# A change to a kernel

A Trainium2 kernel in raw Bass. Each change is traced through the code before it is run; then its result is given, and at the end why.

## The inputs

From the reference program:

~~~python
kernel_name = 'mk_recurrent_d1_jaxref_r4_8a3611'
~~~

The reference program's inputs, by name, type and shape:

~~~text
L0_attn_x: float32 [1, 4096, 256]
L0_attn_time_decay: float32 [256]
L0_attn_time_first: float32 [256]
L0_attn_time_mix_k: float32 [1, 1, 256]
L0_attn_time_mix_v: float32 [1, 1, 256]
L0_attn_time_mix_r: float32 [1, 1, 256]
L0_attn_Wk: float32 [256, 256]
L0_attn_Wv: float32 [256, 256]
L0_attn_Wr: float32 [256, 256]
L0_attn_Wo: float32 [256, 256]
L0_ffn_cn_w1: float32 [256, 256]
L0_ffn_cn_b1: float32 [256]
L0_ffn_cn_w2: float32 [256, 128]
L0_ffn_cn_b2: float32 [128]
L0_ffn_cn_w3: float32 [128, 64]
L0_ffn_cn_b3: float32 [64]
L0_ffn_cn_w4: float32 [64, 1]
L0_ffn_cn_b4: float32 [1]
L0_ffn_gc_w1: float32 [256, 128]
L0_ffn_gc_b1: float32 [128]
L0_ffn_gc_w2: float32 [128, 64]
L0_ffn_gc_b2: float32 [64]
L0_ffn_gc_w3: float32 [64, 1]
L0_ffn_gc_b3: float32 [1]
L0_ffn_adaptive_range: float32 [1]
~~~

## The kernel

This version passes the check below.

~~~python
from contextlib import ExitStack
import concourse.bass as bass
from concourse import mybir
F32 = mybir.dt.float32
ALU = mybir.AluOpType
ACT = mybir.ActivationFunctionType
AX_X = mybir.AxisListType.X
P = 128
EXP_LN_SET = "natural_log_exp_and_others"
LN_EPS = 1e-5
NEG_INF = -1e38
BASE_COUPLING = 0.1
CYCLES = 3
AHEAD = CYCLES
NET_LAG = (-AHEAD, 0, 1)
MIX_LAG = -1
WKV_LAG = 0
Y_LAG = 1
OUT_LAG = 2
TANH_RING = AHEAD + 1
DECAY, FIRST, MIX, CN_B1, CN_B2, CN_B3, CN_B4, GC_B1, GC_B2, GC_B3, RANGE, SIGN, NVEC = (
    0, 2, 4, 10, 12, 13, 14, 15, 16, 17, 18, 19, 20)
class Slot:
    def __init__(self, tiles, base, reg=None):
        self.tiles, self.base, self.reg = tiles, base, reg
    def live(self, lag):
        return 0 <= self.base - lag < self.tiles
    def count(self, lag, per_tile, k=0):
        const = per_tile * (self.base - lag) + k
        if self.reg is None:
            return max(0, min(const, per_tile * self.tiles))
        assert const > 0
        return self.reg * per_tile + const
    def round(self, chain, per_round, k=0):
        const = per_round * (self.base - max(NET_LAG[chain], 0) + 1) + k
        return const if self.reg is None else self.reg * per_round + const
    def tile(self, lag):
        return self.base - lag if self.reg is None else self.reg + (self.base - lag)
def rwkv_coupled_ffn(nc, x, vec, wk_t, wv_t, wr_t, wo_t, cn_w1, cn_w2, cn_w3, cn_w4, gc_w1, gc_w2, gc_w3, out):
    T, C = x.shape
    M = C // P
    TN = 512
    NT = T // TN
    SUB = TN // P
    D2 = cn_w2.shape[1]
    D3 = cn_w3.shape[1]
    SLOTS = NT + OUT_LAG
    LOOPS = ((OUT_LAG + 1, NT - AHEAD), (NT - AHEAD, NT + MIX_LAG))
    assert M == 2 and D2 == P and D3 == 64 and SUB * C == 2 * TN
    x_tiles = x.rearrange("(g s p) c -> g p s c", s=SUB, p=P)
    out_tiles = out.rearrange("(g s p) c -> g p s c", s=SUB, p=P)
    with ExitStack() as ctx:
        def sb(name, *shape):
            return ctx.enter_context(nc.sbuf_tensor(name, [P, *shape], F32))
        def sem(name):
            return ctx.enter_context(nc.semaphore(name))
        vecs = sb("vecs", NVEC)
        w_kvr = sb("w_kvr", 3, M, C)
        w_o = sb("w_o", M, C)
        w_c1 = sb("w_c1", M, C)
        w_c2 = sb("w_c2", M, D2)
        w_c3 = sb("w_c3", D3)
        w_c4 = sb("w_c4", P)
        w_g1 = sb("w_g1", M, D2)
        w_g2 = sb("w_g2", D3)
        w_g3 = sb("w_g3", P)
        ident = sb("ident", P)
        decay_pos = sb("decay_pos", M)
        decay = sb("decay", M)
        neg_first = sb("neg_first", M)
        half_b4 = sb("half_b4", 1)
        half_g3 = sb("half_g3", 1)
        beta = sb("beta", 1)
        alpha = sb("alpha", 1)
        range_sign = sb("range_sign", 1)
        base_sign = sb("base_sign", 1)
        stats = sb("stats", NT, SUB, 6)
        meanvar = sb("meanvar", NT, SUB, 2)
        var_eps = sb("var_eps", NT, SUB)
        power = sb("power", SUB)
        rstd = sb("rstd", NT, SUB)
        shift = sb("shift", NT, SUB)
        tile_sums = sb("tile_sums", M, NT)
        ctx_sum = sb("ctx_sum", M)
        ctx_mean = sb("ctx_mean", M)
        g_h1 = sb("g_h1", 1)
        g_h2 = sb("g_h2", 1)
        g_tanh = sb("g_tanh", 1)
        xt = sb("xt", M, 1 + T)
        diff = sb("diff", M, TN)
        mixed = sb("mixed", 3, M, TN)
        kv = sb("kv", 2, M, TN)
        r_tanh = sb("r_tanh", M, TN)
        rel = sb("rel", M, TN)
        ex = sb("ex", 4, M, TN)
        STATE_Y, TOKEN_Y, STATE_W, TOKEN_W = range(4)
        opq = sb("opq", 3, M, 1 + TN)
        b2v = sb("b2v", M, TN)
        den = sb("den", M, TN)
        num = sb("num", M, TN)
        rec = sb("rec", M, TN)
        y = sb("y", M, TN)
        num_r = sb("num_r", M, TN)
        h1 = [sb(f"h1_{c}", M, TN) for c in range(CYCLES)]
        h2 = [sb(f"h2_{c}", TN) for c in range(CYCLES)]
        h3 = [sb(f"h3_{c}", TN) for c in range(CYCLES)]
        tanh_0 = sb("tanh_0", TANH_RING, TN)
        tanh_c = [None] + [sb(f"tanh_{c}", TN) for c in range(1, CYCLES)]
        coup = [sb(f"coup_{c}", TN) for c in range(CYCLES)]
        turned = [b2v, sb("turned", M, TN)]
        state = [sb(f"state_{c}", M, TN) for c in range(CYCLES)]
        o_tanh = sb("o_tanh", SUB, C)
        gate = sb("gate", SUB, C)
        resid = sb("resid", SUB, C)
        XS = 4
        x_stage = ex[:, :, :, :].rearrange("p a m t -> p a (m t)").rearrange("p a (s c) -> p a s c", c=C)
        xn_stage = kv[:, :, :, :].rearrange("p a m t -> p a (m t)").rearrange("p a (s c) -> p a s c", c=C)
        ps = ctx.enter_context(nc.psum_tensor("ps", [P, 8, TN], F32))
        KVR_BANK = 2 * CYCLES
        GLOBAL_BANK = 2
        tok = ps[:, KVR_BANK:KVR_BANK + 2, :].rearrange("p b t -> p (b t)").rearrange("p (s c) -> p s c", c=C)
        s_vec = sem("vec_loaded")
        s_wc = sem("coupling_weights_loaded")
        s_wg = sem("global_weights_loaded")
        s_wt = sem("rwkv_weights_loaded")
        s_x = [sem(f"x_loaded_{i}") for i in range(XS)]
        s_zero = sem("ident_zeroed")
        s_ident = sem("ident_ready")
        s_init = sem("carries_ready")
        s_decay = sem("decay_ready")
        s_const = sem("constants_ready")
        s_power = sem("power_ready")
        s_stat = sem("stats_done")
        s_mv = sem("meanvar_done")
        s_ve = sem("variance_plus_eps_done")
        s_rstd = sem("rstd_done")
        s_shift = sem("shift_done")
        s_xn_v = sem("xn_vector_done")
        s_xn_s = sem("xn_scalar_done")
        s_xn_p = sem("xn_pool_done")
        s_xt = sem("xt_transposed")
        s_xe = sem("xt_stored")
        s_sum = sem("context_summed")
        s_mean = sem("context_mean_done")
        s_gp = sem("global_layer_done")
        s_ga = sem("global_act_done")
        s_alpha = sem("alpha_ready")
        s_diff = sem("diff_done")
        s_mix = sem("mix_done")
        s_kvr = sem("kvr_done")
        s_kv = sem("kv_stored")
        s_r = sem("r_stored")
        s_rt = sem("r_tanh_done")
        s_o = sem("o_scanned")
        s_rel = sem("rel_done")
        s_relu = sem("output_exponents_done")
        s_arg = sem("state_exponents_done")
        s_ex = sem("exps_done")
        s_b2v = sem("b2v_done")
        s_q = sem("q_scanned")
        s_p = sem("p_scanned")
        s_aq = sem("aq_done")
        s_ap = sem("ap_done")
        s_den = sem("den_done")
        s_bv = sem("bv_done")
        s_num = sem("num_done")
        s_numr = sem("num_times_r_done")
        s_carry = sem("carry_done")
        s_ln = sem("ln_done")
        s_rec = sem("rec_done")
        s_y = sem("y_done")
        s_h1 = [sem(f"h1_pre_{c}") for c in range(CYCLES)]
        s_h2 = [sem(f"h2_pre_{c}") for c in range(CYCLES)]
        s_h3 = [sem(f"h3_pre_{c}") for c in range(CYCLES)]
        s_lg = [sem(f"logit_{c}") for c in range(CYCLES)]
        s_g1 = [sem(f"h1_done_{c}") for c in range(CYCLES)]
        s_g2 = [sem(f"h2_done_{c}") for c in range(CYCLES)]
        s_g3 = [sem(f"h3_done_{c}") for c in range(CYCLES)]
        s_th = [sem(f"tanh_done_{c}") for c in range(CYCLES)]
        s_cs = [sem(f"coupling_done_{c}") for c in range(CYCLES)]
        s_mul = [sem(f"turn_done_{c}") for c in range(CYCLES)]
        s_st = [sem(f"state_done_{c}") for c in range(CYCLES)]
        s_tp = sem("out_transposed")
        s_ot = sem("o_tanh_done")
        s_gate = sem("gate_done")
        s_proj = sem("out_projected")
        s_z = sem("gated_done")
        s_xr = sem("residual_loaded")
        s_add = sem("sum_done")
        s_out = sem("out_stored")
        def last_round(chain, per_round, k):
            assert chain == 1
            return per_round * (NT + 1) + k
        def run_slots(eng, slot_body, drain=None):
            for j in range(LOOPS[0][0]):
                slot_body(Slot(NT, j))
            for first, end in LOOPS:
                with eng.Fori(0, end - first) as i:
                    slot_body(Slot(NT, first, i))
            if drain:
                drain(*(Slot(NT, j) for j in range(LOOPS[-1][1], SLOTS)))
            else:
                for j in range(LOOPS[-1][1], SLOTS):
                    slot_body(Slot(NT, j))
        def xt_cols(slot, lag, first=1):
            if slot.reg is None:
                at = (slot.base - lag) * TN + first
                return xt[:, :, at:at + TN]
            return xt[:, :, bass.ds(slot.reg * TN + ((slot.base - lag) * TN + first), TN)]
        def tanh_of(s, lag):
            if s.reg is None:
                return tanh_0[:, s.tile(lag) % TANH_RING, :]
            return tanh_0[:, :, :].rearrange("p r t -> p (r t)")[
                :, bass.ds((s.tile(lag) % TANH_RING) * TN, TN)]
        def turned_tile(s):
            if s.live(NET_LAG[0]):
                return tok
            return ps[:, 0:2, :].rearrange("p b t -> p (b t)").rearrange("p (s c) -> p s c", c=C)
        def prologue_cols(t):
            return xt[:, :, 1 + t * TN:1 + (t + 1) * TN]
        def source(slot, cycle, lag):
            return xt_cols(slot, lag) if cycle == 0 else state[cycle - 1][:, :, :]
        MIX_AFTER = 2
        PROLOGUE_NET = {1: [(0, 0)], 2: [(0, 1)], 3: [(0, 2)], 4: [(1, 0)], 5: [(1, 1)], 6: [(1, 2)],
                        7: [(2, 0), (2, 1), (2, 2)]}
        block = ctx.enter_context(nc.Block())
        @block.sync
        def _(sp):
            def rows(w):
                return w.rearrange("(k p) n -> p k n", p=P)
            def load_x(g):
                if g >= XS:
                    sp.wait_ge(s_xn_v, g - XS + 1)
                    sp.wait_ge(s_xn_s, 2 * (g - XS + 1))
                    sp.wait_ge(s_xn_p, g - XS + 1)
                sp.dma_start(x_stage[:, g % XS, :, :], x_tiles[g]).then_inc(s_x[g % XS], 16)
            def load_w(dst, src, loaded):
                sp.dma_start(dst, src).then_inc(loaded, 16)
            load_x(0)
            sp.dma_start(vecs[:, :], vec).then_inc(s_vec, 16)
            load_x(1)
            load_w(w_c1[:, :, :], rows(cn_w1), s_wc)
            load_x(2)
            load_w(w_c2[:, :, :], rows(cn_w2), s_wc)
            load_x(3)
            load_w(w_c3[:, :], cn_w3, s_wc)
            load_w(w_c4[0:D3, :], cn_w4, s_wc)
            load_x(4)
            load_w(w_g1[:, :, :], rows(gc_w1), s_wg)
            load_w(w_g2[:, :], gc_w2, s_wg)
            load_w(w_g3[0:D3, :], gc_w3, s_wg)
            load_x(5)
            for i, w in enumerate((wk_t, wv_t, wr_t)):
                load_w(w_kvr[:, i, :, :], rows(w), s_wt)
            load_x(6)
            load_w(w_o[:, :, :], rows(wo_t), s_wt)
            load_x(7)
            def slot_body(s):
                if s.live(OUT_LAG):
                    sp.wait_ge(s_out, s.count(OUT_LAG, 16))
                    sp.dma_start(resid[:, :, :], x_tiles[s.tile(OUT_LAG)]).then_inc(s_xr, 16)
                    if s.live(OUT_LAG - 1):
                        sp.wait_ge(s_add, s.count(OUT_LAG, 1, 1))
                        sp.dma_start(out_tiles[s.tile(OUT_LAG)], resid[:, :, :]).then_inc(s_out, 16)
                    else:
                        for h in range(2):
                            sp.wait_ge(s_add, NT + h)
                            sp.dma_start(out_tiles[NT - 1, :, 2 * h:2 * h + 2, :],
                                         resid[:, 2 * h:2 * h + 2, :]).then_inc(s_out, 16)
            run_slots(sp, slot_body)
            sp.wait_ge(s_out, 16 * (NT + 1))
        @block.gpsimd
        def _(pool):
            nc.gpsimd.memset(ident[:, :], 0.0).then_inc(s_zero, 1)
            pool.wait_ge(s_zero, 1)
            nc.gpsimd.affine_select(out=ident[:, :], in_=ident[:, :], compare_op=ALU.not_equal, fill=1.0,
                                    base=0, pattern=[[-1, P]], channel_multiplier=1).then_inc(s_ident, 1)
            nc.gpsimd.memset(xt[:, :, 0:1], 0.0).then_inc(s_init, 1)
            nc.gpsimd.memset(opq[:, 0, :, 0:1], NEG_INF).then_inc(s_init, 1)
            nc.gpsimd.memset(opq[:, 1:3, :, 0:1], 0.0).then_inc(s_init, 1)
            pool.wait_ge(s_init, 3)
            nc.gpsimd.memset(power[:, :], -0.5).then_inc(s_power, 1)
            pool.wait_ge(s_power, 1)
            def inverse_std(g):
                pool.wait_ge(s_mv, SUB * (g + 1))
                nc.gpsimd.tensor_scalar(var_eps[:, g, :], meanvar[:, g, :, 1], 1.0, LN_EPS, ALU.mult,
                                        ALU.add).then_inc(s_ve, 1)
                pool.wait_ge(s_ve, g + 1)
                nc.gpsimd.tensor_tensor(rstd[:, g, :], var_eps[:, g, :], power[:, :], ALU.pow).then_inc(s_rstd, 1)
            def difference(s):
                if s.live(MIX_LAG):
                    pool.wait_ge(s_mix, s.count(MIX_LAG, 3 * M))
                    nc.gpsimd.tensor_tensor(diff[:, :, :], xt_cols(s, MIX_LAG), xt_cols(s, MIX_LAG, 0),
                                            ALU.subtract).then_inc(s_diff, 1)
            inverse_std(0)
            for g in range(NT):
                if g + 1 < NT:
                    inverse_std(g + 1)
                pool.wait_ge(s_shift, g + 1)
                if g >= 2:
                    pool.wait_ge(s_xt, M * (g - 1))
                nc.gpsimd.tensor_scalar(xn_stage[:, g % 2, 1, :], x_stage[:, g % XS, 1, :], rstd[:, g, 1:2],
                                        shift[:, g, 1:2], ALU.mult, ALU.add).then_inc(s_xn_p, 1)
                if g == MIX_AFTER:
                    pool.wait_ge(s_xe, M)
                    difference(Slot(NT, MIX_LAG))
            pool.wait_ge(s_xe, M * NT)
            def slot_body(s):
                difference(s)
                if s.live(OUT_LAG) and s.live(OUT_LAG - 1):
                    pool.wait_ge(s_xr, s.count(OUT_LAG, 16, 16))
                    pool.wait_ge(s_z, s.count(OUT_LAG, 2, 2))
                    nc.gpsimd.tensor_tensor(resid[:, :, :], gate[:, :, :], resid[:, :, :],
                                            ALU.add).then_inc(s_add, 1)
            run_slots(pool, slot_body)
        @block.scalar
        def _(act):
            act.wait_ge(s_vec, 16)
            nc.scalar.activation(decay_pos[:, :], vecs[:, DECAY:DECAY + M], ACT.Exp).then_inc(s_decay, 1)
            act.wait_ge(s_const, 7)
            def gelu1(c, round_start):
                for m in range(M):
                    act.wait_ge(s_h1[c], round_start(c, M, m + 1))
                    nc.scalar.activation(h1[c][:, m, :], ps[:, 2 * c + m, :], ACT.Gelu,
                                         bias=vecs[:, CN_B1 + m:CN_B1 + m + 1]).then_inc(s_g1[c], 1)
            def gelu2(c, round_start):
                act.wait_ge(s_h2[c], round_start(c, 1, 1))
                nc.scalar.activation(h2[c][:, :], ps[:, 2 * c, :], ACT.Gelu,
                                     bias=vecs[:, CN_B2:CN_B2 + 1]).then_inc(s_g2[c], 1)
            def gelu3(c, round_start):
                act.wait_ge(s_h3[c], round_start(c, 1, 1))
                nc.scalar.activation(h3[c][0:D3, :], ps[0:D3, 2 * c + 1, :], ACT.Gelu,
                                     bias=vecs[0:D3, CN_B3:CN_B3 + 1]).then_inc(s_g3[c], 1)
            def tanh_logit(c, round_start, dst):
                act.wait_ge(s_lg[c], round_start(c, 1, 1))
                nc.scalar.activation(dst, ps[:, 2 * c, :], ACT.Tanh, scale=0.5,
                                     bias=half_b4[:, :]).then_inc(s_th[c], 1)
            def prologue_round(c, per_round, k):
                return k
            def normalise(g):
                act.wait_ge(s_shift, g + 1)
                if g >= 2:
                    act.wait_ge(s_xt, M * (g - 1))
                for k in range(SUB // 2, SUB):
                    nc.scalar.activation(xn_stage[:, g % 2, k, :], x_stage[:, g % XS, k, :], ACT.Identity,
                                         bias=shift[:, g, k:k + 1], scale=rstd[:, g, k:k + 1]
                                         ).then_inc(s_xn_s, 1)
            def store_xt(g):
                for m in range(M):
                    act.wait_ge(s_xt, M * g + m + 1)
                    nc.scalar.activation(xt[:, m, 1 + g * TN:1 + (g + 1) * TN], ps[:, KVR_BANK + m, :],
                                         ACT.Identity, accum_out=tile_sums[:, m, g:g + 1]).then_inc(s_xe, 1)
            nc.scalar.preload_act_table(ACT.Gelu)
            normalise(0)
            for g in range(NT):
                if g + 1 < NT:
                    normalise(g + 1)
                store_xt(g)
                for layer, t in PROLOGUE_NET.get(g, ()):
                    (gelu1, gelu2, gelu3)[layer](t, prologue_round)
            def store_k(s, m):
                act.wait_ge(s_kvr, s.count(WKV_LAG, 6, m + 1))
                act.wait_ge(s_rel, s.count(WKV_LAG, 1))
                nc.scalar.copy(kv[:, 0, m, :], ps[:, KVR_BANK + m, :]).then_inc(s_kv, 1)
            act.wait_ge(s_gp, 1)
            nc.scalar.activation(g_h1[:, :], ps[:, GLOBAL_BANK, 0:1], ACT.Gelu,
                                 bias=vecs[:, GC_B1:GC_B1 + 1]).then_inc(s_ga, 1)
            tanh_logit(0, prologue_round, tanh_0[:, 0, :])
            act.wait_ge(s_gp, 2)
            nc.scalar.activation(g_h2[0:D3, :], ps[0:D3, GLOBAL_BANK, 1:2], ACT.Gelu,
                                 bias=vecs[0:D3, GC_B2:GC_B2 + 1]).then_inc(s_ga, 1)
            tanh_logit(2, prologue_round, tanh_0[:, 2, :])
            act.wait_ge(s_gp, 3)
            nc.scalar.activation(g_tanh[:, :], ps[:, GLOBAL_BANK, 2:3], ACT.Tanh, scale=0.5,
                                 bias=half_g3[:, :]).then_inc(s_ga, 1)
            store_k(Slot(NT, 0), 0)
            store_k(Slot(NT, 0), 1)
            tanh_logit(1, prologue_round, tanh_0[:, 1, :])
            act.wait_ge(s_alpha, 2)
            for c in range(1, CYCLES):
                act.wait_ge(s_th[c], 1)
            def coupling(s, c):
                lag = max(NET_LAG[c], 0)
                if s.live(lag):
                    if c == 0:
                        act.wait_ge(s_th[0], max(1, s.base - AHEAD + 2) + (0 if s.reg is None else s.reg))
                        th = tanh_of(s, 0)
                    elif s.reg is None and s.tile(lag) == NT - 1 and c == 2:
                        act.wait_ge(s_th[1], last_round(1, 1, 1))
                        th = tanh_c[1][:, :]
                    else:
                        act.wait_ge(s_th[c], s.round(c, 1, 1))
                        th = tanh_c[c][:, :]
                    act.wait_ge(s_mul[c], s.count(lag, 1))
                    nc.scalar.activation(coup[c][:, :], th, ACT.Identity, scale=beta[:, :],
                                         bias=alpha[:, :]).then_inc(s_cs[c], 1)
            def store_v(s, m):
                if s.live(WKV_LAG):
                    act.wait_ge(s_kvr, s.count(WKV_LAG, 6, M + m + 1))
                    act.wait_ge(s_bv, s.count(WKV_LAG, 1))
                    nc.scalar.copy(kv[:, 1, m, :], ps[:, KVR_BANK + m, :]).then_inc(s_kv, 1)
            def log_den(s):
                if s.live(Y_LAG):
                    act.wait_ge(s_den, s.count(Y_LAG, 1, 1))
                    act.wait_ge(s_y, s.count(Y_LAG, 1))
                    nc.scalar.activation(rec[:, :, :], den[:, :, :], ACT.Ln).then_inc(s_ln, 1)
            def reciprocal(s):
                if s.live(Y_LAG):
                    act.wait_ge(s_ln, s.count(Y_LAG, 1, 1))
                    nc.scalar.activation(rec[:, :, :], rec[:, :, :], ACT.Exp, scale=-1.0).then_inc(s_rec, 1)
            def output_exponents(s):
                if s.live(WKV_LAG):
                    act.wait_ge(s_rel, s.count(WKV_LAG, 1, 1))
                    for m in range(M):
                        nc.scalar.activation(ex[:, STATE_Y, m, :], rel[:, m, :], ACT.Relu, scale=-1.0,
                                             bias=vecs[:, FIRST + m:FIRST + m + 1]).then_inc(s_relu, 1)
                        nc.scalar.activation(ex[:, TOKEN_Y, m, :], rel[:, m, :], ACT.Relu,
                                             bias=neg_first[:, m:m + 1]).then_inc(s_relu, 1)
            def store_r(s):
                if s.live(WKV_LAG):
                    for m in range(M):
                        act.wait_ge(s_kvr, s.count(WKV_LAG, 6, 2 * M + m + 1))
                        act.wait_ge(s_numr, s.count(WKV_LAG, 1))
                        nc.scalar.copy(r_tanh[:, m, :], ps[:, KVR_BANK + m, :]).then_inc(s_r, 1)
            def exponentials(s):
                if s.live(WKV_LAG):
                    for i, (kind, scale) in enumerate(((STATE_W, 1.0), (TOKEN_W, -1.0))):
                        act.wait_ge(s_arg, s.count(WKV_LAG, 2 * M, M * (i + 1)))
                        nc.scalar.activation(ex[:, kind, :, :], ex[:, kind, :, :], ACT.Exp,
                                             scale=scale).then_inc(s_ex, 1)
                    act.wait_ge(s_relu, s.count(WKV_LAG, 2 * M, 2 * M))
                    nc.scalar.activation(ex[:, 0:2, :, :], ex[:, 0:2, :, :], ACT.Exp, scale=-1.0).then_inc(s_ex, 1)
            def tanh_r(s):
                if s.live(WKV_LAG):
                    act.wait_ge(s_r, s.count(WKV_LAG, M, M))
                    nc.scalar.activation(r_tanh[:, :, :], r_tanh[:, :, :], ACT.Tanh, scale=0.5).then_inc(s_rt, 1)
            def tanh_out(s):
                if s.live(OUT_LAG):
                    for h in range(2):
                        act.wait_ge(s_tp, s.count(OUT_LAG, 2, h + 1))
                        act.wait_ge(s_gate, s.count(OUT_LAG, 2))
                        nc.scalar.activation(o_tanh[:, 2 * h:2 * h + 2, :], turned_tile(s)[:, 2 * h:2 * h + 2, :],
                                             ACT.Tanh, scale=0.5).then_inc(s_ot, 1)
            def exp_session(s):
                if s.live(WKV_LAG) or s.live(Y_LAG):
                    nc.scalar.preload_act_table_set(EXP_LN_SET)
                    log_den(s)
                    store_v(s, 0)
                    reciprocal(s)
                    store_v(s, 1)
                    output_exponents(s)
                    store_r(s)
                    exponentials(s)
                    nc.scalar.preload_act_table(ACT.Gelu)
            def slot_body(s):
                nets = [c for c in (2, 1, 0) if s.live(NET_LAG[c])]
                if s.base > 0:
                    for m in range(M):
                        store_k(s, m)
                coupling(s, 0)
                exp_session(s)
                tanh_r(s)
                for c in (2, 0):
                    if c in nets:
                        gelu1(c, s.round)
                tanh_out(s)
                if 1 in nets:
                    gelu1(1, s.round)
                for layer in (gelu2, gelu3):
                    for c in nets:
                        layer(c, s.round)
                for c in nets:
                    tanh_logit(c, s.round, tanh_of(s, NET_LAG[0]) if c == 0 else tanh_c[c][:, :])
                for c in (2, 1):
                    coupling(s, c)
            def drain(a, b, c):
                for m in range(M):
                    store_k(a, m)
                coupling(a, 0)
                exp_session(a)
                gelu1(1, a.round)
                gelu1(2, a.round)
                tanh_out(a)
                gelu2(1, a.round)
                tanh_r(a)
                gelu2(2, a.round)
                gelu3(1, a.round)
                tanh_logit(1, a.round, tanh_c[1][:, :])
                coupling(a, 1)
                gelu3(2, a.round)
                tanh_logit(2, a.round, tanh_c[2][:, :])
                coupling(a, 2)
                nc.scalar.preload_act_table_set(EXP_LN_SET)
                log_den(b)
                reciprocal(b)
                nc.scalar.preload_act_table(ACT.Gelu)
                gelu1(1, last_round)
                gelu2(1, last_round)
                tanh_out(b)
                gelu3(1, last_round)
                tanh_logit(1, last_round, tanh_c[1][:, :])
                coupling(b, 2)
                tanh_out(c)
            run_slots(act, slot_body, drain)
        @block.vector
        def _(dve):
            V = nc.vector
            dve.wait_ge(s_vec, 16)
            V.tensor_scalar(neg_first[:, :], vecs[:, FIRST:FIRST + M], -1.0, None, ALU.mult).then_inc(s_const, 1)
            V.tensor_scalar(half_b4[:, :], vecs[:, CN_B4:CN_B4 + 1], 0.5, None, ALU.mult).then_inc(s_const, 1)
            V.tensor_scalar(half_g3[:, :], vecs[:, GC_B3:GC_B3 + 1], 0.5, None, ALU.mult).then_inc(s_const, 1)
            V.tensor_tensor(range_sign[:, :], vecs[:, RANGE:RANGE + 1], vecs[:, SIGN:SIGN + 1],
                            ALU.mult).then_inc(s_const, 1)
            V.tensor_scalar(base_sign[:, :], vecs[:, SIGN:SIGN + 1], BASE_COUPLING, None,
                            ALU.mult).then_inc(s_const, 1)
            dve.wait_ge(s_const, 4)
            V.tensor_scalar(beta[:, :], range_sign[:, :], 0.3, None, ALU.mult).then_inc(s_const, 1)
            dve.wait_ge(s_decay, 1)
            V.tensor_scalar(decay[:, :], decay_pos[:, :], -1.0, None, ALU.mult).then_inc(s_const, 1)
            def tile_stats(g):
                dve.wait_ge(s_x[g % XS], 16 * (g // XS + 1))
                for k in range(SUB):
                    V.bn_stats(stats[:, g, k, :], x_stage[:, g % XS, k, :]).then_inc(s_stat, 1)
                for k in range(SUB):
                    dve.wait_ge(s_stat, SUB * g + k + 1)
                    V.bn_aggr(meanvar[:, g, k, :], stats[:, g, k, :]).then_inc(s_mv, 1)
            def tile_shift(g):
                dve.wait_ge(s_rstd, g + 1)
                V.scalar_tensor_tensor(out=shift[:, g, :], in0=meanvar[:, g, :, 0], scalar=-1.0,
                                       in1=rstd[:, g, :], op0=ALU.mult, op1=ALU.mult).then_inc(s_shift, 1)
            def mix(s):
                if s.live(MIX_LAG):
                    prev = xt_cols(s, MIX_LAG, 0)
                    dve.wait_ge(s_diff, s.count(MIX_LAG, 1, 1))
                    for w in range(3):
                        dve.wait_ge(s_kvr, max(0, s.count(MIX_LAG, 6, 2 * w - 4)) if s.reg is None else
                                    s.count(MIX_LAG, 6, 2 * w - 4))
                        for m in range(M):
                            V.scalar_tensor_tensor(out=mixed[:, w, m, :], in0=diff[:, m, :],
                                                   scalar=vecs[:, MIX + M * w + m:MIX + M * w + m + 1],
                                                   in1=prev[:, m, :], op0=ALU.mult, op1=ALU.add
                                                   ).then_inc(s_mix, 1)
            tile_stats(0)
            tile_stats(1)
            tile_shift(0)
            for g in range(NT):
                if g + 2 < NT:
                    tile_stats(g + 2)
                if g + 1 < NT:
                    tile_shift(g + 1)
                if g >= 2:
                    dve.wait_ge(s_xt, M * (g - 1))
                V.tensor_scalar(xn_stage[:, g % 2, 0, :], x_stage[:, g % XS, 0, :], meanvar[:, g, 0, 0:1],
                                rstd[:, g, 0:1], ALU.subtract, ALU.mult).then_inc(s_xn_v, 1)
                if g == MIX_AFTER:
                    mix(Slot(NT, MIX_LAG))
            dve.wait_ge(s_wt, 16 * 4)
            V.tensor_scalar(w_o[:, :, :], w_o[:, :, :], 0.25, None, ALU.mult).then_inc(s_const, 1)
            dve.wait_ge(s_xe, M * NT)
            V.tensor_reduce(ctx_sum[:, :], tile_sums[:, :, :], AX_X, ALU.add).then_inc(s_sum, 1)
            dve.wait_ge(s_sum, 1)
            V.tensor_scalar(ctx_mean[:, :], ctx_sum[:, :], 1.0 / T, None, ALU.mult).then_inc(s_mean, 1)
            dve.wait_ge(s_ga, 3)
            V.tensor_tensor(alpha[:, :], range_sign[:, :], g_tanh[:, :], ALU.mult).then_inc(s_alpha, 1)
            dve.wait_ge(s_alpha, 1)
            V.scalar_tensor_tensor(out=alpha[:, :], in0=alpha[:, :], scalar=0.7, in1=base_sign[:, :],
                                   op0=ALU.mult, op1=ALU.add).then_inc(s_alpha, 1)
            def update(s, c):
                lag = c
                if s.live(lag):
                    last = s.reg is None and s.tile(lag) == NT - 1
                    src = h1[0][:, :, :] if last and c == 2 else source(s, c, lag)
                    dst = h1[0] if last and c == 1 else state[c]
                    dve.wait_ge(s_cs[c], s.count(lag, 1, 1))
                    if c:
                        dve.wait_ge(s_st[c - 1], s.count(lag, M, M))
                    if c == 0 and s.live(OUT_LAG):
                        dve.wait_ge(s_st[2], s.count(OUT_LAG, M, M))
                    tu = turned[c % 2]
                    V.tensor_tensor(tu[:, :, :], coup[c][:, :].unsqueeze(1).to_broadcast([P, M, TN]), src,
                                    ALU.mult).then_inc(s_mul[c], 1)
                    dve.wait_ge(s_mul[c], s.count(lag, 1, 1))
                    if dst is h1[0]:
                        dve.wait_ge(s_h2[0], NT - AHEAD + 1)
                    elif c + 1 < CYCLES:
                        dve.wait_ge(s_h1[c + 1], s.count(lag, M, M))
                        if s.live(lag + 1):
                            dve.wait_ge(s_st[c + 1], s.count(lag + 1, M, M))
                    else:
                        dve.wait_ge(s_tp, s.count(lag, 2))
                    V.tensor_tensor(dst[:, 0, :], src[:, 0, :], tu[:, 1, :], ALU.add).then_inc(s_st[c], 1)
                    V.tensor_tensor(dst[:, 1, :], src[:, 1, :], tu[:, 0, :], ALU.subtract).then_inc(s_st[c], 1)
            O, PN, Q = 0, 1, 2
            def maxima(s):
                if s.live(WKV_LAG):
                    for m in range(M):
                        dve.wait_ge(s_kv, s.count(WKV_LAG, 2 * M, m + 1))
                        dve.wait_ge(s_carry, s.count(WKV_LAG, 1))
                        V.tensor_tensor_scan(opq[:, O, m, 1:1 + TN], decay[:, m:m + 1].to_broadcast([P, TN]),
                                             kv[:, 0, m, :], opq[:, O, m, 0:1], ALU.add, ALU.max).then_inc(s_o, 1)
            def exponents(s):
                if s.live(WKV_LAG):
                    dve.wait_ge(s_o, s.count(WKV_LAG, M, M))
                    dve.wait_ge(s_relu, s.count(WKV_LAG, 2 * M))
                    V.tensor_tensor(rel[:, :, :], opq[:, O, :, 0:TN], kv[:, 0, :, :],
                                    ALU.subtract).then_inc(s_rel, 1)
                    dve.wait_ge(s_rel, s.count(WKV_LAG, 1, 1))
                    for kind, op in ((STATE_W, ALU.min), (TOKEN_W, ALU.max)):
                        for m in range(M):
                            V.tensor_scalar(ex[:, kind, m, :], rel[:, m, :], decay[:, m:m + 1], 0.0, ALU.add,
                                            op).then_inc(s_arg, 1)
            def recurrences(s):
                if s.live(WKV_LAG):
                    dve.wait_ge(s_ex, s.count(WKV_LAG, 3, 2))
                    dve.wait_ge(s_st[0], s.count(0, M, M))
                    dve.wait_ge(s_kv, s.count(WKV_LAG, 2 * M, 2 * M))
                    V.tensor_tensor(b2v[:, :, :], ex[:, TOKEN_W, :, :], kv[:, 1, :, :], ALU.mult).then_inc(s_b2v, 1)
                    for m in range(M):
                        V.tensor_tensor_scan(opq[:, Q, m, 1:1 + TN], ex[:, STATE_W, m, :], ex[:, TOKEN_W, m, :],
                                             opq[:, Q, m, 0:1], ALU.mult, ALU.add).then_inc(s_q, 1)
                    dve.wait_ge(s_b2v, s.count(WKV_LAG, 1, 1))
                    for m in range(M):
                        V.tensor_tensor_scan(opq[:, PN, m, 1:1 + TN], ex[:, STATE_W, m, :], b2v[:, m, :],
                                             opq[:, PN, m, 0:1], ALU.mult, ALU.add).then_inc(s_p, 1)
            def gate_state(s):
                if s.live(OUT_LAG):
                    dve.wait_ge(s_add, s.count(OUT_LAG, 1))
                    for h in range(2):
                        dve.wait_ge(s_ot, s.count(OUT_LAG, 2, h + 1))
                        V.scalar_tensor_tensor(out=gate[:, 2 * h:2 * h + 2, :], in0=o_tanh[:, 2 * h:2 * h + 2, :],
                                               scalar=1.0, in1=turned_tile(s)[:, 2 * h:2 * h + 2, :], op0=ALU.add,
                                               op1=ALU.mult).then_inc(s_gate, 1)
            def denominator(s):
                if s.live(WKV_LAG):
                    dve.wait_ge(s_ex, s.count(WKV_LAG, 3, 3))
                    dve.wait_ge(s_q, s.count(WKV_LAG, M, M))
                    dve.wait_ge(s_ln, s.count(WKV_LAG, 1))
                    V.tensor_tensor(den[:, :, :], ex[:, STATE_Y, :, :], opq[:, Q, :, 0:TN],
                                    ALU.mult).then_inc(s_aq, 1)
                    dve.wait_ge(s_p, s.count(WKV_LAG, M, M))
                    dve.wait_ge(s_numr, s.count(WKV_LAG, 1))
                    V.tensor_tensor(num[:, :, :], ex[:, STATE_Y, :, :], opq[:, PN, :, 0:TN],
                                    ALU.mult).then_inc(s_ap, 1)
                    dve.wait_ge(s_aq, s.count(WKV_LAG, 1, 1))
                    V.tensor_tensor(den[:, :, :], ex[:, TOKEN_Y, :, :], den[:, :, :], ALU.add).then_inc(s_den, 1)
            def numerator(s):
                if s.live(WKV_LAG):
                    V.tensor_tensor(b2v[:, :, :], ex[:, TOKEN_Y, :, :], kv[:, 1, :, :], ALU.mult).then_inc(s_bv, 1)
                    dve.wait_ge(s_ap, s.count(WKV_LAG, 1, 1))
                    V.tensor_copy(opq[:, :, :, 0:1], opq[:, :, :, TN:TN + 1]).then_inc(s_carry, 1)
                    dve.wait_ge(s_bv, s.count(WKV_LAG, 1, 1))
                    V.tensor_tensor(num[:, :, :], num[:, :, :], b2v[:, :, :], ALU.add).then_inc(s_num, 1)
            def wkv_output(s):
                if s.live(Y_LAG):
                    dve.wait_ge(s_rec, s.count(Y_LAG, 1, 1))
                    dve.wait_ge(s_numr, s.count(Y_LAG, 1, 1))
                    dve.wait_ge(s_proj, s.count(Y_LAG, 2))
                    V.tensor_tensor(y[:, :, :], num_r[:, :, :], rec[:, :, :], ALU.mult).then_inc(s_y, 1)
            def times_r(s):
                if s.live(WKV_LAG):
                    dve.wait_ge(s_num, s.count(WKV_LAG, 1, 1))
                    dve.wait_ge(s_rt, s.count(WKV_LAG, 1, 1))
                    if s.live(Y_LAG):
                        dve.wait_ge(s_y, s.count(Y_LAG, 1, 1))
                    V.scalar_tensor_tensor(out=num_r[:, :, :], in0=r_tanh[:, :, :], scalar=1.0, in1=num[:, :, :],
                                           op0=ALU.add, op1=ALU.mult).then_inc(s_numr, 1)
            def gated(s, h):
                if s.live(OUT_LAG):
                    dve.wait_ge(s_gate, s.count(OUT_LAG, 2, h + 1))
                    dve.wait_ge(s_proj, s.count(OUT_LAG, 2, h + 1))
                    V.tensor_tensor(gate[:, 2 * h:2 * h + 2, :], tok[:, 2 * h:2 * h + 2, :],
                                    gate[:, 2 * h:2 * h + 2, :], ALU.mult).then_inc(s_z, 1)
            def slot_body(s):
                update(s, 2)
                update(s, 1)
                maxima(s)
                exponents(s)
                update(s, 0)
                mix(s)
                recurrences(s)
                gate_state(s)
                denominator(s)
                numerator(s)
                wkv_output(s)
                times_r(s)
                for h in range(2):
                    gated(s, h)
            def drain(a, b, c):
                update(a, 2)
                update(a, 1)
                maxima(a)
                exponents(a)
                update(a, 0)
                recurrences(a)
                gate_state(a)
                denominator(a)
                update(b, 1)
                numerator(a)
                wkv_output(a)
                times_r(a)
                for h in range(2):
                    gated(a, h)
                update(b, 2)
                gate_state(b)
                wkv_output(b)
                for h in range(2):
                    gated(b, h)
                update(c, 2)
                gate_state(c)
                dve.wait_ge(s_xr, 16 * NT)
                for h in range(2):
                    gated(c, h)
                    dve.wait_ge(s_z, 2 * (NT - 1) + h + 1)
                    V.tensor_tensor(resid[:, 2 * h:2 * h + 2, :], gate[:, 2 * h:2 * h + 2, :],
                                    resid[:, 2 * h:2 * h + 2, :], ALU.add).then_inc(s_add, 1)
            run_slots(dve, slot_body, drain)
        @block.tensor
        def _(pe):
            mm = nc.tensor.matmul
            pe.wait_ge(s_ident, 1)
            def layer1(c, round_start, src, ready=None):
                if ready:
                    pe.wait_ge(*ready)
                pe.wait_ge(s_th[c], round_start(c, 1, 0))
                for m in range(M):
                    for k in range(M):
                        last = mm(ps[:, 2 * c + m, :], w_c1[:, k, m * P:(m + 1) * P], src[:, k, :],
                                  start=(k == 0), stop=(k == M - 1))
                    last.then_inc(s_h1[c], 1)
            def layer2(c, round_start):
                pe.wait_ge(s_g1[c], round_start(c, M, M))
                for k in range(M):
                    last = mm(ps[:, 2 * c, :], w_c2[:, k, :], h1[c][:, k, :], start=(k == 0), stop=(k == M - 1))
                last.then_inc(s_h2[c], 1)
            def layer3(c, round_start):
                pe.wait_ge(s_g2[c], round_start(c, 1, 1))
                mm(ps[0:D3, 2 * c + 1, :], w_c3[:, :], h2[c][:, :], start=True, stop=True).then_inc(s_h3[c], 1)
            def logits(c, round_start):
                pe.wait_ge(s_g3[c], round_start(c, 1, 1))
                mm(ps[:, 2 * c, :], w_c4[0:D3, :], h3[c][0:D3, :], start=True, stop=True).then_inc(s_lg[c], 1)
            def prologue_round(c, per_round, k):
                return k
            def prologue_net(step):
                for layer, t in PROLOGUE_NET.get(step, ()):
                    if layer == 0:
                        layer1(t, prologue_round, prologue_cols(t), (s_xe, M * (t + 1)))
                    else:
                        (layer2, layer3)[layer - 1](t, prologue_round)
            for g in range(NT):
                pe.wait_ge(s_xn_v, g + 1)
                pe.wait_ge(s_xn_p, g + 1)
                pe.wait_ge(s_xn_s, 2 * (g + 1))
                for m in range(M):
                    if g >= 1:
                        pe.wait_ge(s_xe, M * (g - 1) + m + 1)
                    for k in range(SUB):
                        last = nc.tensor.transpose(ps[:, KVR_BANK + m, k * P:(k + 1) * P],
                                                   xn_stage[:, g % 2, k, m * P:(m + 1) * P], ident[:, :])
                    last.then_inc(s_xt, 1)
                if g == 0:
                    pe.wait_ge(s_wc, 16 * 4)
                prologue_net(g)
            def project(s, w, m):
                pe.wait_ge(s_mix, s.count(WKV_LAG, 3 * M, M * (w + 1)))
                if w == 0:
                    pe.wait_ge(s_z, s.count(OUT_LAG, 2))
                else:
                    pe.wait_ge(s_kv, s.count(WKV_LAG, 2 * M, M * (w - 1) + m + 1))
                for k in range(M):
                    last = mm(ps[:, KVR_BANK + m, :], w_kvr[:, w, k, m * P:(m + 1) * P],
                              mixed[:, w, k, :], start=(k == 0), stop=(k == M - 1))
                last.then_inc(s_kvr, 1)
            pe.wait_ge(s_wg, 16 * 3)
            pe.wait_ge(s_wt, 16 * 4)
            pe.wait_ge(s_xe, M * NT)
            logits(0, prologue_round)
            pe.wait_ge(s_mean, 1)
            for m in range(M):
                last = mm(ps[:, GLOBAL_BANK, 0:1], w_g1[:, m, :], ctx_mean[:, m:m + 1], start=(m == 0),
                          stop=(m == 1))
            last.then_inc(s_gp, 1)
            logits(2, prologue_round)
            pe.wait_ge(s_ga, 1)
            mm(ps[0:D3, GLOBAL_BANK, 1:2], w_g2[:, :], g_h1[:, :], start=True, stop=True).then_inc(s_gp, 1)
            project(Slot(NT, 0), 0, 0)
            pe.wait_ge(s_ga, 2)
            mm(ps[:, GLOBAL_BANK, 2:3], w_g3[0:D3, :], g_h2[0:D3, :], start=True, stop=True).then_inc(s_gp, 1)
            project(Slot(NT, 0), 0, 1)
            pe.wait_ge(s_ga, 3)
            logits(1, prologue_round)
            pe.wait_ge(s_const, 8)
            def turn_state(s):
                if s.live(OUT_LAG):
                    pe.wait_ge(s_st[2], s.count(OUT_LAG, M, M))
                    if not s.live(NET_LAG[0]):
                        pe.wait_ge(s_th[0], NT - AHEAD + 1)
                    for h in range(2):
                        if s.live(NET_LAG[0]):
                            pe.wait_ge(s_r, s.count(WKV_LAG, M, h + 1))
                            pe.wait_ge(s_z, s.count(OUT_LAG, 2))
                        pe.wait_ge(s_gate, s.count(OUT_LAG, 2))
                        for k in (2 * h, 2 * h + 1):
                            for m in range(M):
                                last = nc.tensor.transpose(turned_tile(s)[:, k, m * P:(m + 1) * P],
                                                           state[2][:, m, k * P:(k + 1) * P], ident[:, :])
                        last.then_inc(s_tp, 1)
            def project_out(s, h):
                if s.live(OUT_LAG):
                    pe.wait_ge(s_y, s.count(OUT_LAG, 1, 1))
                    if s.live(NET_LAG[0]):
                        pe.wait_ge(s_gate, s.count(OUT_LAG, 2, h + 1))
                    else:
                        pe.wait_ge(s_r, s.count(WKV_LAG, M, h + 1))
                        pe.wait_ge(s_z, s.count(OUT_LAG, 2))
                    for k in (2 * h, 2 * h + 1):
                        for m in range(M):
                            last = mm(tok[:, k, :], y[:, m, k * P:(k + 1) * P], w_o[:, m, :],
                                      start=(m == 0), stop=(m == M - 1))
                    last.then_inc(s_proj, 1)
            def slot_body(s):
                nets = [c for c in (2, 1, 0) if s.live(NET_LAG[c])]
                if s.live(WKV_LAG):
                    for w in range(3):
                        for m in range(M):
                            if s.base > 0 or w > 0:
                                project(s, w, m)
                if 2 in nets:
                    layer1(2, s.round, state[1], (s_st[1], s.count(1, M, M)))
                if 0 in nets:
                    layer1(0, s.round, xt_cols(s, NET_LAG[0]))
                turn_state(s)
                if 1 in nets:
                    layer1(1, s.round, state[0], (s_st[0], s.count(0, M, M)))
                for c in nets:
                    layer2(c, s.round)
                for h in range(2):
                    project_out(s, h)
                for layer in (layer3, logits):
                    for c in nets:
                        layer(c, s.round)
            def drain(a, b, c):
                for w in range(3):
                    for m in range(M):
                        project(a, w, m)
                layer1(2, a.round, state[1], (s_st[1], a.count(1, M, M)))
                turn_state(a)
                layer1(1, a.round, state[0], (s_st[0], a.count(0, M, M)))
                layer2(1, a.round)
                layer2(2, a.round)
                layer3(1, a.round)
                project_out(a, 0)
                logits(1, a.round)
                project_out(a, 1)
                layer3(2, a.round)
                logits(2, a.round)
                layer1(1, last_round, h1[0], (s_st[1], M * NT))
                layer2(1, last_round)
                turn_state(b)
                project_out(b, 0)
                layer3(1, last_round)
                project_out(b, 1)
                logits(1, last_round)
                for h in range(2):
                    project_out(c, h)
                turn_state(c)
            run_slots(pe, slot_body, drain)
def kernel(**inputs):
    import numpy as np
    import concourse.bacc as bacc
    from concourse import mybir as _mybir
    from concourse.bass_utils import run_bass_kernel_spmd as run
    a = {k: np.asarray(v) for k, v in inputs.items()}
    x = a["L0_attn_x"]
    T, C = x.shape[1:]
    def chunks(v):
        return np.ascontiguousarray(v.reshape(-1, P).T)
    vec = np.zeros((P, NVEC), np.float32)
    vec[:, DECAY:DECAY + 2] = chunks(a["L0_attn_time_decay"])
    vec[:, FIRST:FIRST + 2] = chunks(a["L0_attn_time_first"])
    for i, n in enumerate("kvr"):
        vec[:, MIX + 2 * i:MIX + 2 * i + 2] = chunks(a[f"L0_attn_time_mix_{n}"])
    vec[:, CN_B1:CN_B1 + 2] = chunks(a["L0_ffn_cn_b1"])
    vec[:, CN_B2] = a["L0_ffn_cn_b2"]
    vec[0:64, CN_B3] = a["L0_ffn_cn_b3"]
    vec[:, CN_B4] = a["L0_ffn_cn_b4"]
    vec[:, GC_B1] = a["L0_ffn_gc_b1"]
    vec[0:64, GC_B2] = a["L0_ffn_gc_b2"]
    vec[:, GC_B3] = a["L0_ffn_gc_b3"]
    vec[:, RANGE] = a["L0_ffn_adaptive_range"]
    vec[0:64, SIGN] = 1.0
    vec[64:P, SIGN] = -1.0
    arrays = {
        "x": x.reshape(T, C), "vec": vec,
        "wk_t": a["L0_attn_Wk"].T, "wv_t": a["L0_attn_Wv"].T, "wr_t": a["L0_attn_Wr"].T, "wo_t": a["L0_attn_Wo"].T,
        "cn_w1": a["L0_ffn_cn_w1"], "cn_w2": a["L0_ffn_cn_w2"], "cn_w3": a["L0_ffn_cn_w3"],
        "cn_w4": np.repeat(a["L0_ffn_cn_w4"], P, axis=1),
        "gc_w1": a["L0_ffn_gc_w1"], "gc_w2": a["L0_ffn_gc_w2"],
        "gc_w3": np.repeat(a["L0_ffn_gc_w3"], P, axis=1),
    }
    arrays = {k: np.ascontiguousarray(v) for k, v in arrays.items()}
    nc = bacc.Bacc("TRN2", target_bir_lowering=False, num_devices=1)
    args = [nc.dram_tensor(k, v.shape, _mybir.dt.from_np(v.dtype), kind="ExternalInput").ap()
            for k, v in arrays.items()]
    out = nc.dram_tensor("out", (T, C), F32, kind="ExternalOutput").ap()
    rwkv_coupled_ffn(nc, *args, out)
    r = run(nc, [arrays], core_ids=[0])
    return r.results[0]["out"].reshape(1, T, C)
~~~

## The check

Each version is built for the chip and then run in the instruction-level simulator with its race detector on. The run must end, and the outputs must be finite and agree with the reference within bounds. A version can fail by a data race, a semaphore race, a deadlock, NaN or inf, wrong values, a read of memory that it has not written, or a refusal by the build. The simulator fills memory that was never written with NaN and refuses most reads of bytes that still belong to an earlier tile.

## Change 1, to the kernel above

~~~diff
--- before.py
+++ after.py
@@ -112,6 +112,7 @@
         o_tanh = sb("o_tanh", SUB, C)
         gate = sb("gate", SUB, C)
         resid = sb("resid", SUB, C)
+        last_resid = mixed[:, 0, :, :].rearrange("p m t -> p (m t)").rearrange("p (s c) -> p s c", c=C)
         XS = 4
         x_stage = ex[:, :, :, :].rearrange("p a m t -> p a (m t)").rearrange("p a (s c) -> p a s c", c=C)
         xn_stage = kv[:, :, :, :].rearrange("p a m t -> p a (m t)").rearrange("p a (s c) -> p a s c", c=C)
@@ -186,6 +187,7 @@
         s_proj = sem("out_projected")
         s_z = sem("gated_done")
         s_xr = sem("residual_loaded")
+        s_xl = sem("last_residual_loaded")
         s_add = sem("sum_done")
         s_out = sem("out_stored")
         def last_round(chain, per_round, k):
@@ -259,15 +261,18 @@
                 if s.live(OUT_LAG):
                     sp.wait_ge(s_out, s.count(OUT_LAG, 16))
                     sp.dma_start(resid[:, :, :], x_tiles[s.tile(OUT_LAG)]).then_inc(s_xr, 16)
-                    if s.live(OUT_LAG - 1):
-                        sp.wait_ge(s_add, s.count(OUT_LAG, 1, 1))
-                        sp.dma_start(out_tiles[s.tile(OUT_LAG)], resid[:, :, :]).then_inc(s_out, 16)
-                    else:
-                        for h in range(2):
-                            sp.wait_ge(s_add, NT + h)
-                            sp.dma_start(out_tiles[NT - 1, :, 2 * h:2 * h + 2, :],
-                                         resid[:, 2 * h:2 * h + 2, :]).then_inc(s_out, 16)
-            run_slots(sp, slot_body)
+                    sp.wait_ge(s_add, s.count(OUT_LAG, 1, 1))
+                    sp.dma_start(out_tiles[s.tile(OUT_LAG)], resid[:, :, :]).then_inc(s_out, 16)
+            def drain(a, b, c):
+                slot_body(a)
+                sp.wait_ge(s_kvr, 6 * NT)
+                sp.dma_start(last_resid, x_tiles[NT - 1]).then_inc(s_xl, 16)
+                slot_body(b)
+                for h in range(2):
+                    sp.wait_ge(s_add, NT + h)
+                    sp.dma_start(out_tiles[NT - 1, :, 2 * h:2 * h + 2, :],
+                                 last_resid[:, 2 * h:2 * h + 2, :]).then_inc(s_out, 16)
+            run_slots(sp, slot_body, drain)
             sp.wait_ge(s_out, 16 * (NT + 1))
         @block.gpsimd
         def _(pool):
@@ -307,7 +312,7 @@
             pool.wait_ge(s_xe, M * NT)
             def slot_body(s):
                 difference(s)
-                if s.live(OUT_LAG) and s.live(OUT_LAG - 1):
+                if s.live(OUT_LAG):
                     pool.wait_ge(s_xr, s.count(OUT_LAG, 16, 16))
                     pool.wait_ge(s_z, s.count(OUT_LAG, 2, 2))
                     nc.gpsimd.tensor_tensor(resid[:, :, :], gate[:, :, :], resid[:, :, :],
@@ -490,10 +495,6 @@
                 gelu3(2, a.round)
                 tanh_logit(2, a.round, tanh_c[2][:, :])
                 coupling(a, 2)
-                nc.scalar.preload_act_table_set(EXP_LN_SET)
-                log_den(b)
-                reciprocal(b)
-                nc.scalar.preload_act_table(ACT.Gelu)
                 gelu1(1, last_round)
                 gelu2(1, last_round)
                 tanh_out(b)
@@ -685,6 +686,16 @@
                 times_r(s)
                 for h in range(2):
                     gated(s, h)
+            def last_reciprocal(h):
+                half = slice(h * TN // 2, (h + 1) * TN // 2)
+                dve.wait_ge(s_den, NT)
+                V.reciprocal(rec[:, :, half], den[:, :, half]).then_inc(s_rec, 1)
+            def last_output(h):
+                half = slice(h * TN // 2, (h + 1) * TN // 2)
+                dve.wait_ge(s_rec, NT + h)
+                dve.wait_ge(s_numr, NT)
+                dve.wait_ge(s_proj, 2 * (NT - 1))
+                V.tensor_tensor(y[:, :, half], num_r[:, :, half], rec[:, :, half], ALU.mult).then_inc(s_y, 1)
             def drain(a, b, c):
                 update(a, 2)
                 update(a, 1)
@@ -701,18 +712,21 @@
                 for h in range(2):
                     gated(a, h)
                 update(b, 2)
+                last_reciprocal(0)
+                last_output(0)
                 gate_state(b)
-                wkv_output(b)
+                last_reciprocal(1)
+                last_output(1)
                 for h in range(2):
                     gated(b, h)
                 update(c, 2)
                 gate_state(c)
-                dve.wait_ge(s_xr, 16 * NT)
+                dve.wait_ge(s_xl, 16)
                 for h in range(2):
                     gated(c, h)
                     dve.wait_ge(s_z, 2 * (NT - 1) + h + 1)
-                    V.tensor_tensor(resid[:, 2 * h:2 * h + 2, :], gate[:, 2 * h:2 * h + 2, :],
-                                    resid[:, 2 * h:2 * h + 2, :], ALU.add).then_inc(s_add, 1)
+                    V.tensor_tensor(last_resid[:, 2 * h:2 * h + 2, :], gate[:, 2 * h:2 * h + 2, :],
+                                    last_resid[:, 2 * h:2 * h + 2, :], ALU.add).then_inc(s_add, 1)
             run_slots(dve, slot_body, drain)
         @block.tensor
         def _(pe):
@@ -806,7 +820,10 @@
                         last.then_inc(s_tp, 1)
             def project_out(s, h):
                 if s.live(OUT_LAG):
-                    pe.wait_ge(s_y, s.count(OUT_LAG, 1, 1))
+                    if s.reg is None and s.tile(OUT_LAG) == NT - 1:
+                        pe.wait_ge(s_y, NT + h)
+                    else:
+                        pe.wait_ge(s_y, s.count(OUT_LAG, 1, 1))
                     if s.live(NET_LAG[0]):
                         pe.wait_ge(s_gate, s.count(OUT_LAG, 2, h + 1))
                     else:
~~~

### Trace

**Step 1. Hunks in order.**
- `last_resid`: a view of `mixed[:, 0]`, [P,2,512] seen as [P,4,256]. No new SBUF.
- `s_xl`: new semaphore.
- SP: `slot_body` becomes uniform. A new `drain(a, b, c)` runs `slot_body(a)`, waits `s_kvr`, loads `last_resid` with `s_xl`, runs `slot_body(b)`, then does the two last stores.
- Pool: the guard `s.live(OUT_LAG) and s.live(OUT_LAG - 1)` becomes `s.live(OUT_LAG)`.
- ACT drain: `log_den(b)`, `reciprocal(b)` and two table preloads removed (`s_ln`, `s_rec`; reads `den`, writes `rec`).
- DVE: `last_reciprocal(h)` and `last_output(h)` added, touching `den`, `rec`, `num_r`, `y`, `s_rec`, `s_y`, `s_proj`.
- DVE drain: those calls placed around `gate_state(b)`. The last sum uses `last_resid` and `s_xl`.
- PE: `project_out` waits `s_y >= NT + h` for the last tile.

**Step 2. Slot numbers.** `load_x(0)` to `load_x(7)` match NT = 8. LOOPS = ((3,5),(5,7)). Slots 0 to 2 are unrolled, 3 to 6 looped, and 7, 8, 9 are the drain (a, b, c). The output tile is base - 2, so a, b, c handle tiles 5, 6, 7.

**Step 3. `last_resid` bytes.** Could the DMA overwrite `mixed[:, 0]` before its last reader? The readers are `project(s, 0, m)`. `project` increments `s_kvr` 6 times per tile, 48 in all, and SP waits `s_kvr >= 6 * NT` = 48. The last writer is `mix` for tile 7 in slot 6, and `project(a, ...)` waited for its `s_mix`. The load is ordered after both. DVE waits `s_xl >= 16` before it reads. Closed.

**Step 4. SP counts.** Slot a: `s_out >= 80`, load tile 5, `s_xr` to 96, `s_add >= 6`, store, `s_out` to 96. Slot b: load tile 6, `s_xr` to 112, `s_add >= 7`, store, `s_out` to 112. Then `s_add >= 8` and `>= 9`, two stores, `s_out` to 144. The final wait is 16 * 9 = 144, which agrees. The wait on `s_kvr` sits between a and b: PE issues project(a, ...) early in its drain and those need nothing from tile 6's residual, so no cycle. The total on `s_xr` is 7 loads of 16 = 112, for tiles 0 to 6; the eighth load goes to `s_xl`.

**Step 5. Pool slots.** Does Pool stop at tile 6? The unchanged line is `run_slots(pool, slot_body)` with no drain function, so the `else` branch runs `for j in range(LOOPS[-1][1], SLOTS)`: j = 7, 8, 9.
- j = 7: `s_xr` count min(16*5+16, 128) = 96, available.
- j = 8: 112, available.
- j = 9: `live(OUT_LAG)` is 0 <= 7 < 8, true. The old second condition, `live(1)`, is 0 <= 8 < 8, false; that kept this slot empty before. Now Pool executes `pool.wait_ge(s_xr, s.count(OUT_LAG, 16, 16))`, where count = min(16*7 + 16, 128) = 128.

The only increment of `s_xr` is in SP's `slot_body`. SP's `run_slots` now has a drain, and that drain calls `slot_body` for a and b only. So `s_xr` ends at 112 and the Pool wait for 128 is never met. The old SP code loaded tile 7 into `resid` and reached 128; that load is gone. The wait does not depend on timing.

**Step 6. Would other engines stop sooner?** DVE for the last tile: `last_reciprocal(0)` waits `s_den >= 8`, met by `denominator(a)`. `rec` was last written by ACT for tile 6; `wkv_output(a)` waited `s_rec >= 7`, and its read is complete because `times_r(a)` waits `s_y >= 7`. Then `s_rec` goes 8 and 9 by DVE, and `last_output` waits 8 and 9. ACT increments `s_rec` only 7 times now, all before these, so the waits are unambiguous.

**Step 7. `s_proj >= 14` before `gate_state(b)`: a cycle?** PE needs `project_out(b, 1)`. Ahead of it in PE's queue stand `layer1`/`layer2` of `last_round`, `turn_state(b)` (`s_st[2] >= 14` from `update(b, 2)`, which is earlier on DVE; `s_gate >= 12` from `gate_state(a)`) and `layer3`, fed by ACT `gelu2`, which precedes `tanh_out(b)`. `project_out(b, h)` needs `s_y >= 7`, `s_r >= 16` and `s_z >= 12`, all from slot a or earlier. Nothing there needs `gate_state(b)`. No cycle.

**Step 8. `y` and PE.** `s_y` goes 7, 8, 9. The y halves are tokens 0 to 255 and 256 to 511, and `project_out(c, h)` reads k = 2h, 2h+1, i.e. columns 256h to 256h+255 of each m. With `s_y >= 8 + h` each half is ready. y's previous reader is covered by `s_proj >= 14`. The slices are SBUF fp32 operands on VectorE; the Trainium skill's VectorE page describes reciprocal as an operation that engine has.

**Step 9. Removed ACT block.** `s_ln` ends at 7; the largest waiter is `denominator(a)` at count(0,1) = 7. Met. The Exp/Ln preload goes together with the Gelu reload, so the following `gelu1` keeps the set loaded in `exp_session(a)`.

**Step 10. Tail sum.** Before `gate_state(c)`, `s_add >= 7` orders Pool's read of `gate`. DVE adds two to reach 9, and SP stores finish. Pool alone remains stuck on its extra slot. Since it never passes that wait, its add on `resid` never runs and can make no race or wrong `s_add` count.

**Step 11. Weighing.** The new view, the VectorE reciprocal and the half waits all hold. The certain fault is Pool's slot 9, waiting for `s_xr` 128 while only 112 is ever given. The Pool stream never ends, so the expected outcome is a hang, on every schedule.

Verdict before the run: it deadlocks (chance of passing: 2 in 100).

### Result

The version deadlocked.

~~~text
DeadlockException: Deadlock detected!
simulate(): machine quiescent with 5 timeline(s) still parked — deadlock:
  The program has branches, so an instruction said to be still to come may never run.
  Core 0: PL is stuck at I-312 (EventSemaphore, just before kernel.py:318): residual_loaded (Sem191) is 112 and must be >= 128. Everything found on this core that adds to it has run; SP I-141 (DMACopy, kernel.py:263) is the last in program order.
  Core 0: DVE is stuck at I-2660 (EventSemaphore, just after kernel.py:728): barrier_Pool_Activation_PE_DVE_SP_release (Sem97) is 0 and must be >= 1. PL I-2665 (EventSemaphore) would add 4, but comes 5 instructions after I-312, where PL is stuck.
  Core 0: SP is stuck at I-2662 (EventSemaphore, just after kernel.py:273): barrier_Pool_Activation_PE_DVE_SP_release (Sem97) is 0 and must be >= 1. PL I-2665 (EventSemaphore) would add 4, but comes 5 instructions after I-312, where PL is stuck.
  Core 0: ACT is stuck at I-2656 (EventSemaphore, just after kernel.py:447): barrier_Pool_Activation_PE_DVE_SP_release (Sem97) is 0 and must be >= 1. PL I-2665 (EventSemaphore) would add 4, but comes 5 instructions after I-312, where PL is stuck.
  Core 0: PE is stuck at I-2658 (EventSemaphore, just after kernel.py:818): barrier_Pool_Activation_PE_DVE_SP_release (Sem97) is 0 and must be >= 1. PL I-2665 (EventSemaphore) would add 4, but comes 5 instructions after I-312, where PL is stuck.
~~~

## Trying a fix

Step 5 found this fault: `PL` is `Pool` in slot 9, and `residual_loaded` is `s_xr`, at 112 of 128. The other four engines only await Pool at the closing barrier. A repair must keep Pool out of tile 7, whose sum DVE makes in `last_resid`.

~~~diff
--- before.py
+++ after.py
@@ -313,5 +313,5 @@
             def slot_body(s):
                 difference(s)
-                if s.live(OUT_LAG):
+                if s.live(OUT_LAG) and s.live(OUT_LAG - 1):
                     pool.wait_ge(s_xr, s.count(OUT_LAG, 16, 16))
                     pool.wait_ge(s_z, s.count(OUT_LAG, 2, 2))
~~~

With the second condition, slot 9 is empty on Pool, whose last waits are `s_xr` 112 and `s_z` 14, both supplied. Pool then adds 7 to `s_add` and DVE adds 2, giving the 9 that SP awaits; stores total 144 on `s_out`. The other engines already reached the barrier. What remains unseen is the comparison of values, where the half slices and `V.reciprocal` could still hide a fault; the recount finds none. Chance of passing: 95 in 100.

The patched version passed the check.

The run confirms that the patch cures the fault: Pool skips slot 9, every engine finishes, and the values agree, so the half slices and `V.reciprocal` hold in the simulator; the patched version was not run on a chip. It takes back only the guard edit. `last_resid`, the half-tile waits and the DVE reciprocal stay, and no order is added.

## Why change 1 failed

Rule, from the code and the message: a wait needs enough increments. Before the change, two things protected these lines: SP loaded tile 7's residual through `s_xr`, and the condition `s.live(OUT_LAG - 1)` kept Pool's slot 9 empty. A chip would be harmed too (not run): the Trainium skill's page on debugging hangs lists unsatisfiable semaphore waits as a usual cause.

The trace in hindsight. The trace's verdict was right, and step 5 decided it. The failing run also fits steps 4, 6, 7 and 9: SP, ACT, DVE and PE all reached the closing barrier, so no earlier cycle exists. That the new view, the half-tile waits and the reciprocal on DVE are sound is settled for the simulator by the patched version, which keeps them and passes; for the chip that is not run. Step 10's remark that Pool's add never executes agrees with where the failing run left Pool.

To carry over. When the last iteration's work moves to a separate drain on one engine, run every other engine's loop through that final slot and compare its waits with the increments that remain, especially where a guard that skipped the slot is edited in the same change.
